# A change to a kernel

A Trainium2 kernel in Tile for eight cores. Each change is traced through the code before it is run; then its result is given, and at the end why.

## The inputs

From the reference program:

~~~python
kernel_name = 'mk_adaln_d1_jaxref_r8_ba6dca'
~~~

The reference program's inputs, by name, type and shape, before any split over the cores:

~~~text
L0_attn_x: bfloat16 [4, 512, 256]
L0_attn_W_in: bfloat16 [256, 256]
L0_attn_W_gate: bfloat16 [1024, 256]
L0_attn_b_gate: bfloat16 [1024]
L0_attn_rms_w: bfloat16 [64]
L0_attn_W_out: bfloat16 [256, 256]
L0_ffn_gate_w: bfloat16 [16, 256]
L0_ffn_w1: bfloat16 [16, 352, 256]
L0_ffn_w2: bfloat16 [16, 256, 176]
L0_ffn_shared_w1: bfloat16 [704, 256]
L0_ffn_shared_w2: bfloat16 [256, 352]
L0_c: bfloat16 [4, 256]
L0_wmod: bfloat16 [256, 1536]
~~~

## The kernel

This version passes the check below.

~~~python
import concourse.bass as bass
from concourse import mybir
from concourse.libnrt import PhysicalAddress
from concourse.replica_groups import get_dma_mask_from_physical
BF = mybir.dt.bfloat16
F32 = mybir.dt.float32
ACT = mybir.ActivationFunctionType
OP = mybir.AluOpType
ENG = mybir.EngineType
B_AXES = ("core_a", "core_b")
def input_shard_spec():
    return {
        "L0_attn_x": (B_AXES, None, None),
        "L0_c": (B_AXES, None),
    }
def kernel(tc, ins, outs):
    nc = tc.nc
    with (
        tc.tile_pool(name="sb", bufs=1) as sb,
        tc.tile_pool(name="wk", bufs=4) as wk,
        tc.tile_pool(name="dr", bufs=1, space=bass.MemoryType.DRAM) as dr,
        tc.tile_pool(name="ps", bufs=6, space=bass.MemoryType.PSUM) as ps,
        tc.tile_pool(name="acc", bufs=1, space=bass.MemoryType.PSUM) as accp,
    ):
        with tc.manual_schedule(engines={ENG.PE, ENG.Activation, ENG.DVE, ENG.Pool, ENG.SP}):
            body(tc, nc, ins, outs, sb, wk, dr, ps, accp)
def body(tc, nc, ins, outs, sb, wk, dr, ps, accp):
    V, S, G, T = nc.vector, nc.scalar, nc.gpsimd, nc.tensor
    x = ins["L0_attn_x"]
    w1 = ins["L0_ffn_w1"]
    w2 = ins["L0_ffn_w2"]
    wmod = ins["L0_wmod"]
    out = outs[0].rearrange("b s f -> (b s) f")
    def bank(name, dt=F32):
        return ps.tile([128, 512 if dt == F32 else 1024], dt, name=name, tag="b")
    zer = sb.tile([128, 512], BF, name="zer")
    V.memset(zer[:], 0.0)
    rows = sb.tile([8, 128], BF, name="rows")
    rmr = sb.tile([1, 128], BF, name="rmr")
    eps6 = sb.tile([128, 1], F32, name="eps6")
    V.memset(eps6[:], 1e-6)
    mhalf = sb.tile([128, 4], F32, name="mhalf")
    V.memset(mhalf[:], -0.5)
    hsel = sb.tile([128, 2], BF, name="hsel")
    V.memset(hsel[:], 0.0)
    V.memset(hsel[0:64, 0:1], 1.0 / 64)
    V.memset(hsel[64:128, 1:2], 1.0 / 64)
    half_v = V.partition_id() % 2
    own_v = bass.ds(half_v * 256, 256)
    own_vt = [bass.ds(half_v * 256 + t * 128, 128) for t in range(2)]
    own_t = nc.tensor.partition_id() % 2
    ident = sb.tile([128, 128], BF, name="ident")
    G.memset(ident[:], 1.0)
    G.affine_select(ident[:], ident[:], pattern=[[-1, 128]], compare_op=OP.is_equal, fill=0.0, base=0, channel_multiplier=1)
    py = [accp.tile([128, 512], F32, name=f"py{t}") for t in range(2)]
    idle = [py[1]]
    def warm(n):
        for _ in range(n):
            T.matmul(idle[0][:, 0:256], zer[:, 0:128], zer[:, 0:256], start=True, stop=True)
    xt = sb.tile([128, 4, 256], BF, name="xt")
    xf = x.rearrange("b s f -> (b s) f")
    nc.sync.dma_start(xt[:, 0:2, :], xf[0:256, :].rearrange("(t p) f -> p t f", p=128))
    S.dma_start(xt[:, 2:4, :], xf[256:512, :].rearrange("(t p) f -> p t f", p=128))
    crow = sb.tile([2, 128], BF, name="crow")
    G.dma_start(crow[:], ins["L0_c"].rearrange("b (k p) -> (b k) p", p=128))
    win = sb.tile([128, 2, 256], BF, name="win")
    wm = sb.tile([128, 2, 1536], BF, name="wm")
    wmr = wmod.rearrange("(k p) n -> p k n", p=128)
    S.dma_start(win[:], ins["L0_attn_W_in"].rearrange("(k p) n -> p k n", p=128))
    S.dma_start(wm[:, :, 0:512], wmr[:, :, 0:512])
    b4 = ins["L0_attn_b_gate"].rearrange("(hf h2 t d) -> hf t h2 d", hf=2, h2=2, t=4)
    for hf in range(2):
        G.dma_start(rows[hf * 4:hf * 4 + 4, :].rearrange("t (h d) -> t h d", h=2), b4[hf])
    G.dma_start(rmr[:].rearrange("o (h d) -> o h d", h=2),
                ins["L0_attn_rms_w"].rearrange("(o d) -> o d", o=1).unsqueeze(1).to_broadcast([1, 2, 64]))
    wgT = sb.tile([128, 2, 1024], BF, name="wgT")
    for hf in range(2):
        nc.sync.dma_start_transpose(wgT[:, :, hf * 512:(hf + 1) * 512], ins["L0_attn_W_gate"][hf * 512:(hf + 1) * 512, :])
    gwT = sb.tile([128, 2, 16], BF, name="gwT")
    won = sb.tile([128, 2, 256], BF, name="won")
    nc.sync.dma_start(wm[:, :, 512:1536], wmr[:, :, 512:1536])
    nc.sync.dma_start(won[:], ins["L0_attn_W_out"].rearrange("(k p) n -> p k n", p=128))
    nc.sync.dma_start_transpose(gwT[:], ins["L0_ffn_gate_w"][:, :])
    sw1T = sb.tile([128, 2, 704], BF, name="sw1T")
    w2f = w2.rearrange("e h i -> (e h) i")
    sw2 = ins["L0_ffn_shared_w2"]
    w2T = sb.tile([128, 16, 256], BF, name="w2T")
    w2tn = sb.tile([128, 2, 16, 48], BF, name="w2tn")
    w2t = sb.tile([128, 6, 256], BF, name="w2t")
    sw2T = sb.tile([128, 3, 256], BF, name="sw2T")
    for k in range(2):
        nc.sync.dma_start(w2tn[:, k], w2.rearrange("e (k p) i -> p k e i", p=128)[:, k, :, 128:176])
    w1f = w1.rearrange("e o h -> (e o) h")
    w1T = [sb.tile([128, 2, 4, 352], BF, name=f"w1T{j}") for j in range(4)]
    for j in range(4):
        nc.sync.dma_start_transpose(
            w1T[j][:].rearrange("p k e o -> p k (e o)"), w1f[j * 1408:(j + 1) * 1408, :])
    nc.sync.dma_start_transpose(sw1T[:], ins["L0_ffn_shared_w1"][:, :])
    nc.sync.dma_start_transpose(sw2T[:, 2, :], sw2[:, 224:352])
    for j in range(2):
        nc.sync.dma_start_transpose(
            w2T[:, 8 * j:8 * j + 8, :].rearrange("p e h -> p (e h)"), w2f[j * 2048:(j + 1) * 2048, 0:128])
    nc.sync.dma_start_transpose(sw2T[:, 0:2, :], sw2[:, 0:256])
    st = sb.tile([128, 4, 6], F32, name="st")
    mv = sb.tile([128, 4, 2], F32, name="mv")
    ve1 = sb.tile([128, 4], F32, name="ve1")
    rs1 = sb.tile([128, 4], F32, name="rs1")
    wup = sb.tile([128, 1], F32, name="wup")
    S.activation(wup[:], eps6[:], ACT.Tanh)
    own_s = bass.ds((S.partition_id() % 2) * 256, 256)
    xm = sb.tile([128, 4, 256], BF, name="xm")
    dg1 = [sb.tile([128, 128], BF, name=f"dg1{t}") for t in range(4)]
    def stats1(tt):
        ts = (2 * tt, 2 * tt + 1)
        sl = slice(2 * tt, 2 * tt + 2)
        for t in ts:
            V.bn_stats(st[:, t, :], xt[:, t, :])
        for t in ts:
            V.bn_aggr(mv[:, t, :], st[:, t, :])
        V.tensor_scalar(ve1[:, sl], mv[:, sl, 1], 1e-5, None, op0=OP.add)
        G.tensor_tensor(rs1[:, sl], ve1[:, sl], mhalf[:, 0:2], op=OP.pow)
    def center_s(t):
        S.activation(xm[:, t, :], xt[:, t, :], ACT.Identity, bias=mv[:, t, 0:1], scale=-1.0)
    def diag1(tt):
        for t in (2 * tt, 2 * tt + 1):
            V.tensor_scalar(dg1[t][:], ident[:], rs1[:, t:t + 1], -1.0, op0=OP.mult, op1=OP.mult)
    warm(10)
    pcr = bank("pcr", BF)
    T.transpose(pcr[:, 0:2], crow[:], ident[0:2, 0:2])
    stats1(0)
    th = sb.tile([128, 2], F32, name="th")
    scl = sb.tile([128, 2], BF, name="scl")
    center_s(0)
    center_s(1)
    S.activation(th[:], pcr[:, 0:2], ACT.Tanh, scale=0.5)
    stats1(1)
    V.scalar_tensor_tensor(scl[:], th[:], 1.0, pcr[:, 0:2], op0=OP.add, op1=OP.mult)
    diag1(0)
    V.tensor_scalar(xm[:, 3, :], xt[:, 3, :], mv[:, 3, 0:1], -1.0, op0=OP.subtract, op1=OP.mult)
    center_s(2)
    wgi = [sb.tile([128, 2, 512], BF, name=f"wgi{i}") for i in range(2)]
    def fuse(hf, m, p):
        for k in range(2):
            T.matmul(p[:], win[:, k, m * 128:(m + 1) * 128],
                     wgT[:, k, hf * 512:(hf + 1) * 512].rearrange("p (h2 t d) -> p t h2 d", h2=2, t=4),
                     start=(k == 0), stop=(k == 1))
        return p
    md = sb.tile([128, 12], F32, name="md")
    hT = sb.tile([128, 2, 512], BF, name="hT")
    rms = sb.tile([128, 1], F32, name="rms")
    bg = sb.tile([128, 2, 4], F32, name="bg")
    bgh = sb.tile([128, 2, 4], F32, name="bgh")
    pt = [[bank("pt") for _ in range(2)] for _ in range(2)]
    def tr1(tt):
        for k in range(2):
            for t in range(2):
                q = 2 * tt + t
                T.matmul(pt[tt][k][:, t * 128:(t + 1) * 128], xm[:, q, k * 128:(k + 1) * 128], dg1[q][:], start=True, stop=True)
    def mod1_v(tt):
        V.tensor_scalar(hT[:, 0, tt * 256:tt * 256 + 256], pt[tt][0][:, 0:256], md[:, 2:3], md[:, 0:1], op0=OP.mult, op1=OP.add)
    def mod1_s(tt):
        S.activation(hT[:, 1, tt * 256:tt * 256 + 256], pt[tt][1][:, 0:256], ACT.Identity, bias=md[:, 1:2], scale=md[:, 3:4])
    f00 = fuse(0, 0, py[0])
    S.copy(wgi[0][:, 0, :], f00[:])
    pm = bank("pm")
    for j in range(4):
        for k in range(2):
            T.matmul(pm[:, j:j + 1], wm[:, k, j * 128:(j + 1) * 128], scl[:, k:k + 1], start=(k == 0), stop=(k == 1))
    V.tensor_scalar(md[:, 0:2], pm[:, 0:2], 0.5, None, op0=OP.mult)
    V.tensor_scalar(md[:, 2:4], pm[:, 2:4], 0.5, 1.0, op0=OP.mult, op1=OP.add)
    tr1(0)
    f01 = fuse(0, 1, bank("pwg"))
    diag1(1)
    mod1_s(0)
    S.copy(wgi[0][:, 1, 0:256], f01[:, 0:256])
    mod1_v(0)
    tr1(1)
    T.transpose(pm[:, 0:4].bitcast(BF), rows[:], ident[0:8, 0:8])
    f1 = [fuse(1, 0, py[1])]
    mod1_s(1)
    mod1_v(1)
    V.tensor_scalar(bgh[:].rearrange("p hf t -> p (hf t)"), pm[:, 0:4].bitcast(BF), 0.5, None, op0=OP.mult)
    V.tensor_copy(bg[:].rearrange("p hf t -> p (hf t)"), pm[:, 0:4].bitcast(BF))
    V.tensor_copy(wgi[0][:, 1, 256:512], f01[:, 256:512])
    def gate(hf, t, sl, n):
        pg = bank("pg")
        for k in range(2):
            T.matmul(pg[:, 0:n], wgi[hf][:, k, t * 128:(t + 1) * 128], hT[:, k, sl], start=(k == 0), stop=(k == 1))
        return pg
    ft = [sb.tile([128, 512], F32, name=f"ft{h}") for h in range(2)]
    it = [sb.tile([128, 512], BF, name=f"it{h}") for h in range(2)]
    ct = [sb.tile([128, 512], BF, name=f"ct{h}") for h in range(2)]
    ic = [sb.tile([128, 512], BF, name=f"ic{h}") for h in range(2)]
    cc = [sb.tile([128, 512], F32, name=f"cc{h}") for h in range(2)]
    ot = [sb.tile([128, 256], BF, name=f"ot{h}") for h in range(2)]
    full, lo, hi = slice(0, 512), slice(0, 256), slice(256, 512)
    def f_gate(hf, sl):
        n = sl.stop - sl.start
        pf = gate(hf, 1, sl, n)
        S.activation(ft[hf][:, sl], pf[:, 0:n], ACT.Tanh, bias=bgh[:, hf, 1:2], scale=0.5)
    def i_gate(hf):
        G.tensor_scalar(ft[hf][:], ft[hf][:], 0.5, 0.5, op0=OP.mult, op1=OP.add)
        pi = gate(hf, 0, full, 512)
        S.activation(it[hf][:], pi[:], ACT.Exp, bias=bg[:, hf, 0:1])
    def c_gate(hf, sl):
        n = sl.stop - sl.start
        pc = gate(hf, 3, sl, n)
        S.activation(ct[hf][:, sl], pc[:, 0:n], ACT.Tanh, bias=bg[:, hf, 3:4])
    def scan_in(hf, sl):
        V.tensor_tensor(ic[hf][:, sl], it[hf][:, sl], ct[hf][:, sl], op=OP.mult)
    def scan(hf, sl):
        V.tensor_tensor_scan(cc[hf][:, sl], ft[hf][:, sl], ic[hf][:, sl],
                             cc[hf][:, 255:256] if sl.start else 0.0, op0=OP.mult, op1=OP.add)
    f_gate(0, lo)
    f1.append(fuse(1, 1, bank("pwg")))
    f_gate(0, hi)
    i_gate(0)
    c_gate(0, full)
    for m in range(2):
        V.tensor_copy(wgi[1][:, m, :], f1[m][:])
    scan_in(0, full)
    scan(0, full)
    f_gate(1, full)
    i_gate(1)
    c_gate(1, full)
    scan_in(1, full)
    scan(1, full)
    pm2 = bank("pm2")
    for i, j in enumerate((4, 5, 10, 11, 6, 7, 8, 9)):
        for k in range(2):
            T.matmul(pm2[:, i:i + 1], wm[:, k, j * 128:(j + 1) * 128], scl[:, k:k + 1], start=(k == 0), stop=(k == 1))
    prm = bank("prm", BF)
    T.transpose(prm[:, 0:1], rmr[:], ident[0:1, 0:1])
    S.activation(md[:, 4:10], pm2[:, 0:6], ACT.Copy, scale=0.5)
    S.activation(md[:, 10:12], pm2[:, 6:8], ACT.Copy, scale=0.5, bias=1.0)
    gg = sb.tile([128, 6], F32, name="gg")
    sg = sb.tile([128, 4], F32, name="sg")
    G.tensor_scalar(sg[:], md[:, 4:8], 0.0, 0.5, op0=OP.is_ge, op1=OP.subtract)
    G.tensor_tensor(gg[:, 0:4], md[:, 4:8], sg[:], op=OP.mult)
    G.tensor_scalar(gg[:, 0:4], gg[:, 0:4], 0.125, 4.0, op0=OP.max, op1=OP.mult)
    G.tensor_tensor(gg[:, 0:4], gg[:, 0:4], sg[:], op=OP.mult)
    wos = sb.tile([128, 2, 256], BF, name="wos")
    woT = sb.tile([128, 2, 256], BF, name="woT")
    sq = [sb.tile([128, 256], BF, name=f"sq{h}") for h in range(2)]
    vv = [sb.tile([128, 4], F32, name=f"vv{h}") for h in range(2)]
    rsc = [sb.tile([128, 4], BF, name=f"rsc{h}") for h in range(2)]
    hh = sb.tile([128, 2, 256], BF, name="hh")
    pos = []
    def ogate(hf, po):
        S.activation(ot[hf][:], po[:, 0:256], ACT.Tanh, bias=bgh[:, hf, 2:3], scale=0.5)
    def meansq(hf):
        p = bank("pms")
        for t in range(2):
            T.matmul(p[:, t * 2:t * 2 + 2], sq[hf][:, t * 128:(t + 1) * 128], hsel[:], start=True, stop=True)
        return p
    def spread(hf, t, p):
        for h2 in range(2):
            T.matmul(p[h2 * 64:h2 * 64 + 64, 0:128],
                     rsc[hf][:, t * 2 + h2:t * 2 + h2 + 1].to_broadcast([128, 64]), ident[:], start=True, stop=True)
    cn = [[sb.tile([128, 128], F32, name=f"cn{h}{t}") for t in range(2)] for h in range(2)]
    tn = [[sb.tile([128, 128], BF, name=f"tn{h}{t}") for t in range(2)] for h in range(2)]
    def normed(hf, t, p):
        V.tensor_tensor(cn[hf][t][:], cc[hf][:, own_vt[t]], p[:, 0:128], op=OP.mult)
        S.activation(tn[hf][t][:], cn[hf][t][:], ACT.Tanh, scale=rms[:])
    def gated(hf, t):
        tl = slice(t * 128, (t + 1) * 128)
        V.tensor_tensor(hh[:, hf, tl], ot[hf][:, tl], tn[hf][t][:], op=OP.mult)
    S.activation(sq[0][:], cc[0][:, own_s], ACT.Square)
    po = [gate(hf, 2, bass.ds(own_t * 256, 256), 256) for hf in range(2)]
    ogate(0, po[0])
    ms0 = meansq(0)
    S.activation(vv[0][:], ms0[:, 0:4], ACT.Identity, bias=eps6[:])
    G.tensor_tensor(rsc[0][:], vv[0][:], mhalf[:], op=OP.pow)
    ogate(1, po[1])
    w2tv = w2tn[:].rearrange("p k e (q c) -> p k (e q) c", q=8)
    for c0, nch in ((0, 4), (4, 2)):
        p = bank("pw2", BF)
        for c in range(c0, c0 + nch):
            for k in range(2):
                o_ = (c - c0) * 256 + k * 128
                T.transpose(p[:, o_:o_ + 128], w2tv[:, k, :, c], ident[:])
        S.copy(w2t[:, c0:c0 + nch, :].rearrange("p c h -> p (c h)"), p[:, 0:256 * nch])
    V.tensor_tensor(sq[1][:], cc[1][:, own_v], cc[1][:, own_v], op=OP.mult)
    V.tensor_copy(rms[:], prm[:, 0:1])
    ms1 = meansq(1)
    pr = [bank("pr") for t in range(2)]
    for t in range(2):
        spread(0, t, pr[t])
    def w_out(d):
        V.tensor_scalar(wos[:, d, :], won[:, d, :], gg[:, d:d + 1], 0.5, op0=OP.mult, op1=OP.mult)
    w_out(0)
    V.tensor_scalar(vv[1][:], ms1[:, 0:4], 1e-6, None, op0=OP.add)
    for t in range(2):
        G.tensor_tensor(rsc[1][:, 2 * t:2 * t + 2], vv[1][:, 2 * t:2 * t + 2], mhalf[:, 0:2], op=OP.pow)
    w_out(1)
    V.reciprocal(gg[:, 4:6], gg[:, 2:4])
    pw = bank("pw", BF)
    for c in range(2):
        for d in range(2):
            T.transpose(pw[:, c * 256 + d * 128:c * 256 + (d + 1) * 128], wos[:, d, c * 128:(c + 1) * 128], ident[:])
    S.copy(woT[:].rearrange("p c d -> p (c d)"), pw[:, 0:512])
    for hf in range(2):
        V.tensor_scalar(ot[hf][:], ot[hf][:], 1.0, None, op0=OP.add)
    for t in range(2):
        normed(0, t, pr[t])
    px = py
    for t in range(2):
        T.matmul(px[t][:, 0:256], ident[:], xt[:, bass.ds(own_t * 2 + t, 1), :].squeeze(1), start=True, stop=False)
    for t in range(2):
        spread(1, t, pr[t])
    pt2 = [[bank("pt2") for _ in range(2)] for _ in range(2)]
    pl = bank("pl")
    idle[0] = pl
    warm(3)
    normed(1, 0, pr[0])
    normed(1, 1, pr[1])
    for hf in range(2):
        for t in range(2):
            gated(hf, t)
    grd = dr.tile([2, 2, 128], F32, name="grd")
    gbr = sb.tile([128, 2, 256], F32, name="gbr")
    G.dma_start(grd[:].rearrange("a k p -> p (a k)"), gg[:, 2:6])
    S.activation(wup[:], eps6[:], ACT.Silu)
    w1t = sb.tile([128, 2, 2, 16, 48], BF, name="w1t")
    def w1_tail(j):
        for k in range(2):
            G.tensor_copy(w1t[:, k, :, 4 * j:4 * j + 4, :],
                          w1T[j][:, k].rearrange("p e (u o) -> p u e o", u=2)[:, :, :, 128:176])
    w1_tail(0)
    w1_tail(1)
    x2 = sb.tile([128, 2, 256], F32, name="x2")
    h2T = sb.tile([128, 2, 256], BF, name="h2T")
    st2 = sb.tile([128, 2, 6], F32, name="st2")
    mv2 = sb.tile([128, 2, 2], F32, name="mv2")
    ve2 = sb.tile([128, 2], F32, name="ve2")
    rs2 = sb.tile([128, 2], F32, name="rs2")
    xn2 = sb.tile([128, 2, 256], BF, name="xn2")
    dg = [sb.tile([128, 128], BF, name=f"dg{t}") for t in range(2)]
    for t in range(2):
        for hf in range(2):
            T.matmul(px[t][:, 0:256], hh[:, hf, t * 128:(t + 1) * 128], woT[:, hf, :], start=False, stop=(hf == 1))
    def ve2_(t):
        V.tensor_scalar(ve2[:, t:t + 1], mv2[:, t, 1:2], 1e-5, None, op0=OP.add)
        G.tensor_tensor(rs2[:, t:t + 1], ve2[:, t:t + 1], mhalf[:, t:t + 1], op=OP.pow)
    def aggr2(t):
        V.bn_aggr(mv2[:, t, :], st2[:, t, :])
        S.activation(xn2[:, t, :], px[t][:, 0:256], ACT.Identity, bias=mv2[:, t, 0:1], scale=-1.0)
    V.bn_stats(st2[:, 0, :], px[0][:, 0:256])
    aggr2(0)
    V.bn_stats(st2[:, 1, :], px[1][:, 0:256])
    ve2_(0)
    aggr2(1)
    ve2_(1)
    G.dma_start(gbr[:].rearrange("p a h -> p (a h)"),
                grd[:].rearrange("a k p -> (a k p)").unsqueeze(0).to_broadcast([128, 512]))
    warm(9)
    for t in range(2):
        tl = slice(t * 128, (t + 1) * 128)
        V.tensor_scalar(dg[t][:], ident[:], rs2[:, t:t + 1], -1.0, op0=OP.mult, op1=OP.mult)
        if t:
            warm(1)
        for k in range(2):
            T.matmul(pt2[t][k][:, 0:128], xn2[:, t, k * 128:(k + 1) * 128], dg[t][:], start=True, stop=True)
    for t in range(2):
        tl = slice(t * 128, (t + 1) * 128)
        V.tensor_scalar(h2T[:, 0, tl], pt2[t][0][:, 0:128], md[:, 10:11], md[:, 8:9], op0=OP.mult, op1=OP.add)
        S.activation(h2T[:, 1, tl], pt2[t][1][:, 0:128], ACT.Identity, bias=md[:, 9:10], scale=md[:, 11:12])
    for t in range(2):
        S.copy(x2[:, t, :], px[t][:, 0:256])
    w1_tail(2)
    w1_tail(3)
    xg = sb.tile([128, 256], F32, name="xg")
    xh = sb.tile([128, 256], BF, name="xh")
    xl = sb.tile([128, 256], BF, name="xl")
    w1tv = w1t[:].rearrange("p k u e (q c) -> p k u (e q) c", q=8)
    G.memset(sw2T[0:32, 2, :], 0.0)
    units = ([("e", e) for e in range(6)] + [("t", c) for c in range(6)] + [("s", 0), ("s", 128)]
             + [("e", e) for e in range(6, 16)] + [("s", 224)])
    groups = [units[u:u + 2] for u in range(0, 25, 2)]
    u_of = {un: i for i, un in enumerate(units)}
    mm = sb.tile([128, 25, 256], BF, name="mm")
    CB = sb.tile([128, 16, 256], BF, name="CB")
    CBt = sb.tile([128, 256], BF, name="CBt")
    def lhs(kind, c, k, up):
        if kind == "s":
            return sw1T[:, k, up * 352 + c:up * 352 + c + 128]
        if kind == "e":
            return w1T[c // 4][:, k, c % 4, up * 176:up * 176 + 128]
        return w1tv[:, k, up, :, c]
    acts = {}
    def first(g, between=None):
        grp = groups[g]
        n = 256 * len(grp)
        pg, pu = bank("pg1"), bank("pu1")
        parts = (slice(0, 128), slice(128, 256)) if g == 0 else (slice(0, 256),)
        for ts in parts:
            for up, p in ((0, pg), (1, pu)):
                if up and between:
                    between()
                for i, (kind, c) in enumerate(grp):
                    for k in range(2):
                        T.matmul(p[:, i * 256 + ts.start:i * 256 + ts.stop], lhs(kind, c, k, up), h2T[:, k, ts],
                                 start=(k == 0), stop=(k == 1))
        sl_ = wk.tile([128, 512], BF, name="sl")
        S.activation(sl_[:, 0:n], pg[:, 0:n], ACT.Silu)
        if g in (2, 4, 6, 8, 10):
            us = wk.tile([128, 512], BF, name="us")
            S.copy(us[:, 0:n], pu[:, 0:n])
            pu = us
        acts[g] = (sl_, pu)
    def glu(g):
        grp = groups[g]
        u0, n = u_of[grp[0]], 256 * len(grp)
        sl_, pu = acts.pop(g)
        V.tensor_tensor(mm[:, u0:u0 + len(grp), :].rearrange("p c t -> p (c t)"), pu[:, 0:n], sl_[:, 0:n], op=OP.mult)
    def weigh(g):
        grp = groups[g]
        u0 = u_of[grp[0]]
        kind, c0 = grp[0]
        if kind == "e":
            V.tensor_tensor(mm[:, u0:u0 + 2, :], mm[:, u0:u0 + 2, :], CB[:, c0:c0 + 2, :], op=OP.mult)
        elif kind == "t":
            V.tensor_tensor(mm[:, u0:u0 + 2, :], mm[:, u0:u0 + 2, :], CBt[:].unsqueeze(1).to_broadcast([128, 2, 256]), op=OP.mult)
    def rhs2(u):
        kind, c = units[u]
        if kind == "s":
            return sw2T[:, {0: 0, 128: 1, 224: 2}[c], :]
        return w2T[:, c, :] if kind == "e" else w2t[:, c, :]
    def second(t, g):
        for un in groups[g]:
            u = u_of[un]
            T.matmul(py[t][:, 0:256], mm[:, u, t * 128:(t + 1) * 128], rhs2(u), start=(u == 6), stop=(u == 24))
    ls = sb.tile([128, 2, 16], F32, name="ls")
    m8 = sb.tile([128, 2, 8], F32, name="m8")
    nm = sb.tile([128, 2], F32, name="nm")
    tz = sb.tile([128, 2, 16], F32, name="tz")
    den = sb.tile([128, 2, 16], F32, name="den")
    ex = sb.tile([128, 2, 16], F32, name="ex")
    sm = sb.tile([128, 2], F32, name="sm")
    cmb = sb.tile([128, 2, 16], BF, name="cmb")
    cmx = sb.tile([128, 2, 16, 8], BF, name="cmx")
    cbT = sb.tile([16, 256], BF, name="cbT")
    cbd = dr.tile([16, 256], BF, name="cbd")
    pct = []
    def logits():
        for t in range(2):
            for k in range(2):
                T.matmul(pl[:, t * 16:(t + 1) * 16], h2T[:, k, t * 128:(t + 1) * 128], gwT[:, k, :], start=(k == 0), stop=(k == 1))
        V.tensor_copy(ls[:].rearrange("p t e -> p (t e)"), pl[:, 0:32])
        for t in range(2):
            V.max(m8[:, t, :], ls[:, t, :])
        V.tensor_scalar(nm[:], m8[:, :, 0], -0.5, None, op0=OP.mult)
        for t in range(2):
            S.activation(tz[:, t, :], ls[:, t, :], ACT.Tanh, bias=nm[:, t:t + 1], scale=0.5)
    def combine_rows():
        pct.append(bank("pct"))
        for t in range(2):
            T.matmul(pct[0][0:16, t * 128:(t + 1) * 128], cmb[:, t, :], ident[:], start=True, stop=True)
    first(0, logits)
    V.tensor_scalar(den[:], tz[:], -1.0, 1.0, op0=OP.mult, op1=OP.add)
    V.reciprocal(den[:], den[:])
    glu(0)
    first(1)
    for t in range(2):
        V.scalar_tensor_tensor(ex[:, t, :], tz[:, t, :], 1.0, den[:, t, :], op0=OP.add, op1=OP.mult, accum_out=sm[:, t:t + 1])
    V.reciprocal(sm[:], sm[:])
    glu(1)
    first(2)
    for t in range(2):
        V.tensor_scalar(ex[:, t, :], ex[:, t, :], sm[:, t:t + 1], None, op0=OP.mult)
    for t in range(2):
        V.scalar_tensor_tensor(cmb[:, t, :], ls[:, t, :], m8[:, t, 5:6], ex[:, t, :], op0=OP.is_ge, op1=OP.mult)
    glu(2)
    first(3, combine_rows)
    V.tensor_copy(cbT[:], pct[0][0:16, 0:256])
    nc.sync.dma_start(cbd[:], cbT[:])
    for j in range(4):
        nc.sync.dma_start(CB[:, 4 * j:4 * j + 4, :], cbd[4 * j:4 * j + 4, :].unsqueeze(0).to_broadcast([128, 4, 256]))
    for t in range(2):
        V.tensor_copy(cmx[:, t], cmb[:, t, :].unsqueeze(2).to_broadcast([128, 16, 8]))
    glu(3)
    first(4)
    pcb = bank("pcb")
    for t in range(2):
        T.matmul(pcb[:, t * 128:(t + 1) * 128], cmx[:, t].rearrange("p e q -> p (e q)"), ident[:], start=True, stop=True)
    S.copy(CBt[:], pcb[:, 0:256])
    glu(4)
    weigh(3)
    first(5)
    glu(5)
    weigh(4)
    first(6)
    glu(6)
    weigh(5)
    V.tensor_tensor(xg[:], x2[:, 1, :], gbr[:, 1, :], op=OP.mult)
    G.tensor_copy(xh[:], xg[:])
    G.tensor_tensor(xl[:], xg[:], xh[:], op=OP.subtract)
    first(7)
    glu(7)
    weigh(0)
    first(8)
    glu(8)
    weigh(1)
    weigh(2)
    second(0, 3)
    first(9)
    glu(9)
    weigh(7)
    second(0, 4)
    second(0, 5)
    second(0, 6)
    first(10)
    glu(10)
    weigh(8)
    second(0, 0)
    second(0, 1)
    first(11)
    weigh(9)
    glu(11)
    second(0, 2)
    second(1, 3)
    T.matmul(py[1][:, 0:256], ident[:], xh[:], start=False, stop=False)
    T.matmul(py[1][:, 0:256], ident[:], xl[:], start=False, stop=False)
    second(0, 7)
    first(12)
    weigh(10)
    glu(12)
    weigh(11)
    for g in (8, 9, 10, 11):
        second(0, g)
    second(1, 4)
    second(0, 12)
    mine = [sb.tile([128, 256], BF, name=f"mine{t}") for t in range(2)]
    every = [sb.tile([128, 8, 256], BF, name=f"every{t}") for t in range(2)]
    outv = out.rearrange("(r a p) f -> a p r f", r=8, p=128)
    cores = [PhysicalAddress.from_phys(p) for p in range(128)]
    by_logical = {pa.to_logical(): pa for pa in cores}
    peers = 16 * 3 + 8 * 4
    def send(cl, t):
        for arm in tc.SwitchCoreId([ENG.Pool], n=128):
            rank = arm.logical % 8
            first_rank = by_logical[arm.logical - rank]
            if rank:
                cl.remote_dma(every[t][:, rank, :], mine[t][:], remote_sem=cl.sems[t], pid=first_rank.pnc,
                              routing_id=first_rank.rid, dma_engine_mask=get_dma_mask_from_physical(arm.pa.phys, first_rank.phys))
            else:
                if t == 0:
                    cl.wait_entry_barrier(synchronizes=[e[:] for e in every])
                cl.wait_inc(cl.sems[t], peers, acquire=[every[t][:]])
    with tc.collective(replica_groups=[list(range(8))], shared_outs=[e[:] for e in every], sems=2) as cl:
        yg = wk.tile([128, 256], F32, name="yg")
        V.tensor_tensor(yg[:], py[0][:, 0:256], gbr[:, 0, :], op=OP.mult)
        V.tensor_tensor(mine[0][:], yg[:], x2[:, 0, :], op=OP.add)
        send(cl, 0)
        for g in (5, 0, 1, 2, 6, 7, 8, 9, 10, 11, 12):
            second(1, g)
        V.tensor_tensor(mine[1][:], py[1][:, 0:256], gbr[:, 0, :], op=OP.mult)
        send(cl, 1)
    pid = nc.sync.partition_id()
    with tc.If(pid == 0):
        for t in range(2):
            nc.sync.dma_start(outv[t][:, 0, :], mine[t][:])
            nc.sync.dma_start(outv[t][:, 1:8, :], every[t][:, 1:8, :])
~~~

## The check

Each version is built for the chip and then run in the instruction-level simulator with its race detector on. The run must end, and the outputs must be finite and agree with the reference within bounds. A version can fail by a data race, a semaphore race, a deadlock, NaN or inf, wrong values, a read of memory that it has not written, or a refusal by the build. The simulator fills memory that was never written with NaN and refuses most reads of bytes that still belong to an earlier tile. Tile gives a tile its slot at its first write; tiles of one tag take their slots in the order in which the code first writes them, while other ready work may be reordered; a deadlock over slots is found when the kernel is built.

## Change 1, to the kernel above

~~~diff
--- before.py
+++ after.py
@@ -139,8 +139,8 @@
     V.tensor_scalar(xm[:, 3, :], xt[:, 3, :], mv[:, 3, 0:1], -1.0, op0=OP.subtract, op1=OP.mult)
     center_s(2)
     wgi = [sb.tile([128, 2, 512], BF, name=f"wgi{i}") for i in range(2)]
-    def fuse(hf, m, p):
-        for k in range(2):
+    def fuse(hf, m, p, ks=(0, 1)):
+        for k in ks:
             T.matmul(p[:], win[:, k, m * 128:(m + 1) * 128],
                      wgT[:, k, hf * 512:(hf + 1) * 512].rearrange("p (h2 t d) -> p t h2 d", h2=2, t=4),
                      start=(k == 0), stop=(k == 1))
@@ -212,9 +212,10 @@
         V.tensor_tensor_scan(cc[hf][:, sl], ft[hf][:, sl], ic[hf][:, sl],
                              cc[hf][:, 255:256] if sl.start else 0.0, op0=OP.mult, op1=OP.add)
     f_gate(0, lo)
-    f1.append(fuse(1, 1, bank("pwg")))
+    f1.append(fuse(1, 1, bank("pwg"), (0,)))
     f_gate(0, hi)
     i_gate(0)
+    fuse(1, 1, f1[1], (1,))
     c_gate(0, full)
     for m in range(2):
         V.tensor_copy(wgi[1][:, m, :], f1[m][:])
@@ -298,7 +299,7 @@
     for c in range(2):
         for d in range(2):
             T.transpose(pw[:, c * 256 + d * 128:c * 256 + (d + 1) * 128], wos[:, d, c * 128:(c + 1) * 128], ident[:])
-    S.copy(woT[:].rearrange("p c d -> p (c d)"), pw[:, 0:512])
+    S.copy(woT[:, 0, :], pw[:, 0:256])
     for hf in range(2):
         V.tensor_scalar(ot[hf][:], ot[hf][:], 1.0, None, op0=OP.add)
     for t in range(2):
@@ -311,12 +312,15 @@
     pt2 = [[bank("pt2") for _ in range(2)] for _ in range(2)]
     pl = bank("pl")
     idle[0] = pl
-    warm(3)
     normed(1, 0, pr[0])
+    S.copy(woT[:, 1, :], pw[:, 256:512])
+    gated(0, 0)
+    gated(0, 1)
+    for t in range(2):
+        T.matmul(px[t][:, 0:256], hh[:, 0, t * 128:(t + 1) * 128], woT[:, 0, :], start=False, stop=False)
     normed(1, 1, pr[1])
-    for hf in range(2):
-        for t in range(2):
-            gated(hf, t)
+    gated(1, 0)
+    gated(1, 1)
     grd = dr.tile([2, 2, 128], F32, name="grd")
     gbr = sb.tile([128, 2, 256], F32, name="gbr")
     G.dma_start(grd[:].rearrange("a k p -> p (a k)"), gg[:, 2:6])
@@ -337,8 +341,7 @@
     xn2 = sb.tile([128, 2, 256], BF, name="xn2")
     dg = [sb.tile([128, 128], BF, name=f"dg{t}") for t in range(2)]
     for t in range(2):
-        for hf in range(2):
-            T.matmul(px[t][:, 0:256], hh[:, hf, t * 128:(t + 1) * 128], woT[:, hf, :], start=False, stop=(hf == 1))
+        T.matmul(px[t][:, 0:256], hh[:, 1, t * 128:(t + 1) * 128], woT[:, 1, :], start=False, stop=True)
     def ve2_(t):
         V.tensor_scalar(ve2[:, t:t + 1], mv2[:, t, 1:2], 1e-5, None, op0=OP.add)
         G.tensor_tensor(rs2[:, t:t + 1], ve2[:, t:t + 1], mhalf[:, t:t + 1], op=OP.pow)
@@ -388,19 +391,16 @@
             return w1T[c // 4][:, k, c % 4, up * 176:up * 176 + 128]
         return w1tv[:, k, up, :, c]
     acts = {}
-    def first(g, between=None):
-        grp = groups[g]
-        n = 256 * len(grp)
-        pg, pu = bank("pg1"), bank("pu1")
-        parts = (slice(0, 128), slice(128, 256)) if g == 0 else (slice(0, 256),)
-        for ts in parts:
-            for up, p in ((0, pg), (1, pu)):
-                if up and between:
-                    between()
-                for i, (kind, c) in enumerate(grp):
-                    for k in range(2):
-                        T.matmul(p[:, i * 256 + ts.start:i * 256 + ts.stop], lhs(kind, c, k, up), h2T[:, k, ts],
-                                 start=(k == 0), stop=(k == 1))
+    def open_group(g):
+        acts[g] = (bank("pg1"), bank("pu1"))
+    def products(g, up, ts=slice(0, 256)):
+        p = acts[g][up]
+        for i, (kind, c) in enumerate(groups[g]):
+            for k in range(2):
+                T.matmul(p[:, i * 256 + ts.start:i * 256 + ts.stop], lhs(kind, c, k, up), h2T[:, k, ts], start=(k == 0), stop=(k == 1))
+    def gate_half(g):
+        n = 256 * len(groups[g])
+        pg, pu = acts[g]
         sl_ = wk.tile([128, 512], BF, name="sl")
         S.activation(sl_[:, 0:n], pg[:, 0:n], ACT.Silu)
         if g in (2, 4, 6, 8, 10):
@@ -408,6 +408,13 @@
             S.copy(us[:, 0:n], pu[:, 0:n])
             pu = us
         acts[g] = (sl_, pu)
+    def first(g, between=None):
+        open_group(g)
+        products(g, 0)
+        if between:
+            between()
+        products(g, 1)
+        gate_half(g)
     def glu(g):
         grp = groups[g]
         u0, n = u_of[grp[0]], 256 * len(grp)
@@ -456,11 +463,22 @@
         pct.append(bank("pct"))
         for t in range(2):
             T.matmul(pct[0][0:16, t * 128:(t + 1) * 128], cmb[:, t, :], ident[:], start=True, stop=True)
-    first(0, logits)
+    t0, t1 = slice(0, 128), slice(128, 256)
+    open_group(0)
+    open_group(1)
+    products(0, 0, t0)
+    products(0, 1, t0)
+    products(1, 0, t0)
+    logits()
+    products(0, 0, t1)
+    products(0, 1, t1)
+    gate_half(0)
     V.tensor_scalar(den[:], tz[:], -1.0, 1.0, op0=OP.mult, op1=OP.add)
     V.reciprocal(den[:], den[:])
     glu(0)
-    first(1)
+    products(1, 0, t1)
+    products(1, 1)
+    gate_half(1)
     for t in range(2):
         V.scalar_tensor_tensor(ex[:, t, :], tz[:, t, :], 1.0, den[:, t, :], op0=OP.add, op1=OP.mult, accum_out=sm[:, t:t + 1])
     V.reciprocal(sm[:], sm[:])
~~~

### Trace

1. Hunks in diff order.
 - `fuse` gains `ks=(0, 1)`; the two default calls are unaltered.
 - `fuse(1, 1, bank("pwg"), (0,))` comes before `f_gate(0, hi)`, and `fuse(1, 1, f1[1], (1,))` after `i_gate(0)`: one tag-"b" bank, `win`, `wgT`.
 - The `woT` copy becomes `woT[:, 0, :]` from `pw[:, 0:256]` and, later, `woT[:, 1, :]` from `pw[:, 256:512]`.
 - `warm(3)` goes; `gated(0, *)` moves ahead of `normed(1, 1)`; the hf=0 products into `px` move up with `stop=False`.
 - The later `px` loop keeps only hf=1, with `stop=True`.
 - `first` is split into `open_group`, `products`, `gate_half`; `acts[g]` holds banks first, then the (silu, up) pair.
 - Groups 0 and 1 are interleaved around a single `logits()`.

2. Does the split of `fuse(1, 1)` compute the same sum? The first call runs k=0 with `start=(k == 0)` true and `stop` false; the second runs k=1 with start false, stop true. Both address `p[:]`, all 512 columns. The Trainium skill's PSUM page says a `first_mm` matmul clears bits over its own bank, so a start elsewhere is harmless. Between the halves the PE runs `gate(0, 1, hi)` and `gate(0, 0, full)`, each into its own `bank("pg")`, and two live tiles share no bank. `f1[1]` is the appended return value, so it exists at the second call. The reader `V.tensor_copy(wgi[1][:, m, :], f1[m][:])` is written after the k=1 call. The sum is intact.

3. Can holding that bank open lock the six slots? First writes in order: pcr, pm, pt00, pt01, pwg(f01), pt10, pt11, pg(lo), pwg(f11), pg(hi), pg(i), pg(c). pt11 takes pcr's slot, freed by `scl`, which reads only `th` and `pcr`. By pg(lo) six are taken: pm, pt00, pt01, f01, pt10, pt11. pt00 and pt01 are freed by `mod1_v(0)` and `mod1_s(0)`; pt10 and pt11 by the second mod pair; pm by the `bgh`/`bg` reads; f01 by its V copy. All stand in the V and S queues before any gate, and need only PE work already issued. From there pg(lo), f11, pg(hi), pg(i), pg(c) make five. The bank was released by the same V copy before the change, so its lifetime end has not moved. There is no cycle: the k=1 matmul waits on no later S or V instruction.

4. Is the copy of `woT` still the same layout? The transposes write `pw[:, c * 256 + d * 128 : ...]`, and the old flat copy mapped column c*256+j to `woT[:, c, j]`. `pw[:, 0:256]` to `woT[:, 0, :]` and `pw[:, 256:512]` to `woT[:, 1, :]` cover c=0 and c=1. The pw tile is BF, 1024 wide, 2 KiB, one bank. Both halves are written before hf=1 is read: `woT[:, 1, :]` is used only in the later loop. ScalarE may read PSUM at any dtype.

5. Queues round the moved normed and gated lines.
 - V: cn[0][0], cn[0][1], cn[1][0], hh(0,0), hh(0,1), cn[1][1], hh(1,0), hh(1,1).
 - S: woT half 0, tn[0][0], tn[0][1], tn[1][0], woT half 1, tn[1][1].
 - PE: pw, px start for t=0,1, spread(1,0), spread(1,1), hf=0 products t=0,1.

 Does anything wait in a circle? spread(1,t) overwrites `pr[t]` and waits for cn[0][t] on V and `rsc[1]` from Pool. cn[1][0] waits on spread(1,0), which precedes the hf=0 products. hh(0,t) waits on tn[0][t], which is ahead of tn[1][0] on S. The hf=0 products wait on hh(0,*) and woT half 0 and on nothing later. cn[1][1] waits on spread(1,1), already issued. The order is acyclic.

6. Is `hh[:, 0, ...]` complete when read? `gated(0, t)` reads `ot[0]`, raised by 1.0 on V earlier, and `tn[0][t]`. Both halves t=0 and t=1 are written before the two T.matmul lines, with `t * 128:(t + 1) * 128`. V's own read-after-write on `ot` crosses one engine; the VectorE page warns that queue order alone is not enough there, but Tile makes the semaphores from access history, and these are ordinary tiles with plain slices.

7. Accumulation in `px`: ident with start=True, then hf=0 with both flags false, then hf=1 with stop=True. Does any start land in py[0] or py[1] in between? `idle[0]` becomes `pl` before any remaining `warm`, spread writes `pr`, and the hf=0 lines have start=False. The bits of columns 0:256 stay set, so all three terms add. The readers, `bn_stats`, `aggr2` and `S.copy(x2...)`, come after the hf=1 loop.

8. Removing `warm(3)` moves the first write of `pl` to `warm(9)`. Is `pl` read first? Its reader is `V.tensor_copy(ls..., pl[:, 0:32])`, after the logits matmuls with start at k=0 write exactly 32 columns. For slots, pr0, pr1 and pw are the recent live tiles at `warm(9)`; pw is freed by the second S copy, pr by cn[1][t], all queued ahead. pl then pt2 four times gives five.

9. Slots in the new opening. `open_group` only calls tile(); a slot is taken at first write. Order: pg0, pu0, pg1, then pl is reused, later pu1. Held at pg0: pl and up to four pt2, making six. pu0 needs pt2[0][0] or pt2[0][1] freed; those are released by the t=0 writes of h2T, which `products(0, 0, t0)` needs anyway. pg1 takes the other. With the t=1 modulations on V and S, which depend only on earlier PE work, pt2[1] frees also. Then pl, pg0, pu0, pg1, pu1 are five; pg of group 2 is a sixth at most; pu of group 2 can take pl (freed by the `ls` copy) or pg0 (freed by Silu of group 0). `gate_half(0)` stands on S after `tz`, whose inputs come from pl through V. No wait points back at group 1. For group 3, pct is still written between pg and pu, as before.

10. Do all columns get written, without one start damaging another? Group 0 has two units: for t0 columns 0:128 and 256:384, for t1 128:256 and 384:512, in both banks. Group 1: pg t0 then t1, pu with the default slice 0:256. Each (i, ts) runs k=0 then k=1 back to back, so no open sum is cut by a later start clearing bits; finished data stays, since only bits are cleared. `gate_half(0)` follows both t1 calls; `gate_half(1)` follows `products(1, 1)`.

11. Was `logits` needed twice? The old loop called it in each of two parts, repeating the same values from complete `h2T`. One call fills `ls`, `m8`, `nm` and `tz` before `den`. `h2T` for both t is written before it in code order.

12. State of `acts`: `open_group(1)` sets `acts[1]`, `glu(0)` pops only `acts[0]`, and `gate_half(1)` replaces the banks before `glu(1)` pops. `glu` still reads one PSUM operand and one SBUF operand. "sl" is requested in the old order, g=0 then 1.

13. Weighing: no fault was found. The riskiest new access is the early hf=0 matmul into `px` with the group left open across `normed(1, 1)`; it is left open by `stop=False` there and closed by `start=False, stop=True` on the hf=1 line, with no start in those banks between. The residual risk is slot pressure around the interleaved groups, which the counts in step 9 cover. The forecast is that the version passes.

Verdict before the run: it passes the check (chance of passing: 92 in 100).

### Result

The version passed the check.

## Why change 1 passed

A near version read memory that it had not written, or went out of bounds:

~~~text
concourse.bass_interp.WorkerFailure: Worker process crashed during simulation: 1 (exit code 1), 2 (exit code 1), 3 (exit code 1), 4 (exit code 1), 5 (exit code 1), 6 (exit code 1), 7 (exit code 1), 8 (exit code 1)
Worker 1 raised RuntimeError: Attempt to read data for sbuf tensor hh_353 (id: 70) accessed memory that's uninitialized
(The other workers' errors are in this exception's `raised`, and on stderr.)
~~~

From that version to this one:

~~~diff
--- before.py
+++ after.py
@@ -313,10 +313,10 @@
     pl = bank("pl")
     idle[0] = pl
-    for t in range(2):
-        T.matmul(px[t][:, 0:256], hh[:, 0, t * 128:(t + 1) * 128], woT[:, 0, :], start=False, stop=False)
     normed(1, 0, pr[0])
     S.copy(woT[:, 1, :], pw[:, 256:512])
     gated(0, 0)
     gated(0, 1)
+    for t in range(2):
+        T.matmul(px[t][:, 0:256], hh[:, 0, t * 128:(t + 1) * 128], woT[:, 0, :], start=False, stop=False)
     normed(1, 1, pr[1])
     gated(1, 0)
~~~

The most fragile place is the early half of the output projection. `T.matmul(px[t][:, 0:256], hh[:, 0, t * 128:(t + 1) * 128], woT[:, 0, :], start=False, stop=False)` reads `hh`, whose hf=0 half is written only by `gated(0, 0)` and `gated(0, 1)`. In this version both calls stand above the matmuls, so Tile, which derives dependencies from the access history in code order, sees write then read and makes the PE wait.

The near version differs only in that loop's position: it stood above `normed(1, 0, pr[0])` and both `gated` calls. No write of `hh` preceded it, so no wait could be made, and the run stopped with "Attempt to read data for sbuf tensor hh_353 (id: 70) accessed memory that's uninitialized". The rule comes from Tile's dependency tracking and the message.

The other operand, `woT[:, 0, :]`, is written earlier by `S.copy(woT[:, 0, :], pw[:, 0:256])`. The sum stays open through `stop=False`, and the later hf=1 products use `start=False`. The PSUM page says a matmul without `first_mm` adds where the bit is set; the identity product with `start=True` set those bits, and no later start lands in either `px` bank before the hf=1 products.

On a chip. No chip run of this version is shown, and a pass in the simulator leaves that open.

The trace in hindsight. The forecast was right. Step 6 decided it: both `gated(0, t)` calls are written before the two `px` products; step 7 closed the accumulation. The pass settles the slot doubts of steps 3 and 9 for the build. The count in step 9 holds: `pu1` is first written by `products(1, 1)`, after `gate_half(0)`, so pl, pg0, pu0, pg1 and pu1 are at most five. Step 1 is false where it says "the two default calls are unaltered": three calls of `fuse` keep the default, `fuse(0, 0, py[0])`, `fuse(0, 1, bank("pwg"))` and `fuse(1, 0, py[1])`. Step 12's "one PSUM operand and one SBUF operand" holds for groups 0 and 1, but not for groups 2, 4, 6, 8 and 10, where `pu = us` makes both operands of `glu` SBUF tiles. Neither slip touches the verdict.

To carry over. When a Tile change moves a matmul earlier to start an accumulation sooner, check that every write of each operand slice stands above it in code order, and that no `start=True` reaches that bank before the sum's last product, or the sum's own columns until the sum is read.
